# A change to a kernel

A Trainium2 kernel in raw Bass. Each change is traced through the code before it is run; then its result is given, and at the end why.

## The inputs

From the reference program:

~~~python
kernel_name = 'mk_cond_seq_d4_seqx_r8_79cba3'
~~~

The reference program's inputs, by name, type and shape:

~~~text
x: float32 [32, 128, 144]
cond_1152: float32 [32, 144]
L0_cond_P: float32 [144, 64]
L0_cond_W: float32 [2016, 144]
L0_cond_b: float32 [2016]
L1_cond_qkv_w: float32 [144, 432]
L1_cond_qkv_b: float32 [432]
L1_cond_proj_w: float32 [144, 144]
L1_cond_proj_b: float32 [144]
L1_cond_fc1_w: float32 [144, 576]
L1_cond_fc1_b: float32 [576]
L1_cond_fc2_w: float32 [576, 144]
L1_cond_fc2_b: float32 [144]
L1_cond_ada_w: float32 [144, 864]
L1_cond_ada_b: float32 [864]
L2_cond_g1: float32 [1]
L2_cond_g2: float32 [1]
L2_cond_qkv_w: float32 [432, 144]
L2_cond_qkv_b: float32 [432]
L2_cond_qg: float32 [1]
L2_cond_kg: float32 [1]
L2_cond_proj_w: float32 [144, 144]
L2_cond_proj_b: float32 [144]
L2_cond_fc1_w: float32 [576, 144]
L2_cond_fc1_b: float32 [576]
L2_cond_fc2_w: float32 [144, 576]
L2_cond_fc2_b: float32 [144]
L2_cond_ada_w: float32 [864, 144]
L2_cond_ada_b: float32 [864]
L3_cond_w_adaln: float32 [144, 864]
L3_cond_b_adaln: float32 [864]
L3_cond_w_qkv: float32 [144, 432]
L3_cond_b_qkv: float32 [432]
L3_cond_w_proj: float32 [144, 144]
L3_cond_b_proj: float32 [144]
L3_cond_w_gate: float32 [144, 4]
L3_cond_w1: float32 [4, 144, 576]
L3_cond_b1: float32 [4, 576]
L3_cond_w2: float32 [4, 576, 144]
L3_cond_b2: float32 [4, 144]
~~~

## The kernel

This version passes the check below. Parts that the changes do not touch are left out, as marked.

~~~python
from contextlib import ExitStack
import numpy as np
import concourse.bass as bass
from concourse import mybir
F32 = mybir.dt.float32
BF16 = mybir.dt.bfloat16
ACT = mybir.ActivationFunctionType
ALU = mybir.AluOpType
AX = mybir.AxisListType
P = 128
B = 32
T = 128
D = 144
DT = D - P
H = 16
DH = D // H
HID = 4 * D
MT = 5
HL = HID - 4 * P
R = 64
E = 4
L = 3
G = 4
PAIRS = B // 2
SLOT = 64
# ... lines 26 to 37 stand in the diff
    with ctx:
        def sb(name, shape, dt=F32):
            return ctx.enter_context(nc.sbuf_tensor(name, shape, dt))
        def sem(name):
            return ctx.enter_context(nc.semaphore(name))
        bank = [ctx.enter_context(nc.psum_tensor(f"bank{i}", [P, 512], F32)) for i in range(8)]
        x_all = sb("x_all", [P, B, D])
        gate_all = sb("gate_all", [P, 2, B, D])
        ident = sb("ident", [P, P])
        identb = sb("identb", [P, P], BF16)
        w_main = [sb(f"w_main{l}", [P, MAIN_W[l]]) for l in range(L)]
        w_tail = [sb(f"w_tail{l}", [DT + 1, TAIL_W[l]]) for l in range(L)]
        w_last = [sb(f"w_last{l}", [HL + 1, LAST_W[l]]) for l in range(L)]
        mod = sb("mod", [P, L, 4, B])
        modt = sb("modt", [DT, L, 4, B])
        mean_all = sb("mean_all", [P, B])
        rstd_all = sb("rstd_all", [P, B])
        var_all = sb("var_all", [P, B])
        stats = sb("stats", [P, 2, 6])
        aggr = sb("aggr", [P, 2, 2])
        mhalf = sb("mhalf", [P, 1])
# ... lines 59 to 62 left out
        w_in = [sem(f"w_in{l}") for l in range(L)]
        ones_ready = sem("ones_ready")
# ... lines 65 to 515 left out
        def variance(dve, rms, both, b, done, ms, count):
            if rms:
                nc.vector.scalar_tensor_tensor(out=both[:, 1:2], in0=both[:, 0:1], scalar=both[:, 0:1], in1=both[:, 1:2], op0=ALU.mult, op1=ALU.add).then_inc(ms, 1)
                dve.wait_ge(ms, count + 1)
                nc.vector.tensor_scalar(var_all[:, bass.ds(b, 1)], both[:, 1:2], 1e-24 / D, None, ALU.max).then_inc(done, 1)
            else:
                nc.vector.tensor_copy(mean_all[:, bass.ds(b, 1)], both[:, 0:1])
                nc.vector.tensor_scalar(var_all[:, bass.ds(b, 1)], both[:, 1:2], 1e-6, None, ALU.add).then_inc(done, 1)
        with ExitStack() as c:
# ... lines 525 to 559 left out
            with nc.Block() as block:
# ... lines 561 to 567 left out
                            nc.tensor.transpose(b_tp[0:DT, T:2 * T], hn[:, w, P:D], ident[:, :]).then_inc(S["ht_mm"], 1)
# ... lines 569 to 585 left out
                            nc.tensor.matmul(b_mm[:, 0:3 * D], ht1[:, w, :], w_tail[0][:, 0:3 * D], start=False, stop=True).then_inc(S["qkv_mm"], 1)
# ... lines 587 to 591 left out
                            nc.tensor.matmul(b_pj[:, 0:D], at1[:, u, :], w_tail[0][:, 3 * D:4 * D], start=False, stop=True).then_inc(S["proj_mm"], 1)
# ... lines 593 to 596 left out
                    def step(b, u, front=True, middle=True, sums=True, last=True):
                        w = 1 - u
                        if middle:
                            act.wait_ge(S["sub_done"], b + 1)
                            nc.scalar.activation(prob[:, u, :, :], score[:, u, :, :], ACT.Exp, scale=SM).then_inc(S["exp_done"], 1)
                        if front:
                            act.wait_ge(S["qkv_mm"], b + 2)
                            nc.scalar.copy(qkv[:, w, :], b_mm[:, 0:3 * D]).then_inc(S["qkv_done"], 1)
                        if last:
                            act.wait_ge(S["y_mm"], b - 1)
                            nc.scalar.copy(at0[:, u, :], b_ty[:, 0:T]).then_inc(S["y_done"], 1)
                            nc.scalar.copy(at1[0:DT, u, :], b_ty[0:DT, T:2 * T]).then_inc(S["y_done"], 1)
# ... lines 609 to 611 left out
                    def step(b, u, front=True, middle=True, sums=True, last=True):
                        w = 1 - u
                        if middle:
                            pool.wait_ge(S["exp_done"], b + 1)
                            if sums and last:
                                pool.wait_ge(S["pvsum_mm"], b - 1)
                            nc.gpsimd.tensor_tensor(pv_prod[:, u, :, :, :], prob[:, u, :, :].rearrange("p h k -> p k h").unsqueeze(3).to_broadcast([P, H, H, DH]),
                                                    qkv[:, u, 2 * D:3 * D].rearrange("p (k d) -> p k d", d=DH).unsqueeze(2).to_broadcast([P, H, H, DH]), ALU.mult).then_inc(S["pv_done"], 1)
                        if last:
                            pool.wait_ge(S["var_new"], b - 1)
                            nc.gpsimd.tensor_tensor(rstd_all[:, bass.ds(b - 2, 1)], var_all[:, bass.ds(b - 2, 1)], mhalf[:, :], ALU.pow).then_inc(S["rstd_new"], 1)
# ... lines 623 to 626 left out
                    def step(b, u, front=True, middle=True, sums=True, last=True):
                        if not sums:
                            return
                        w = 1 - u
                        sp.wait_ge(S["out_done"], b)
                        sp.dma_start(turned[b - 1].rearrange("h t d -> t h d"), out_h[:, w, :].rearrange("p (h d) -> p h d", d=DH)).then_inc(S["turn_out"], 16)
                        sp.wait_ge(S["turn_out"], b * 16)
                        sp.dma_start(y[:, w, :], turned[b - 1].rearrange("h t d -> (h t d)").rearrange("(p q) -> p q", q=D)).then_inc(S["turn_in"], 16)
                    drive(nc.sync, step)
                @block.vector
                def _(dve):
                    def step(b, u, front=True, middle=True, sums=True, last=True):
# ... lines 639 to 641 left out
                            nc.vector.tensor_scalar(hn[:, w, :], x_all[:, nb, :], mean_all[:, bass.ds(nb, 1)], rstd_all[:, bass.ds(nb, 1)], ALU.subtract, ALU.mult).then_inc(S["hn_done"], 1)
                        if middle:
                            dve.wait_ge(S["qkv_done"], b + 1)
                            heads = qkv[:, u, :].rearrange("p (s h d) -> p s h d", s=3, d=DH)
# ... lines 646 to 649 left out
                            nc.vector.tensor_scalar(ht0[:, w, :], b_tp[:, 0:T], mod[:, 0, 1, bass.ds(nb, 1)], mod[:, 0, 0, bass.ds(nb, 1)], ALU.mult, ALU.add).then_inc(S["ht_done"], 1)
                            nc.vector.tensor_scalar(ht1[0:DT, w, :], b_tp[0:DT, T:2 * T], modt[:, 0, 1, bass.ds(nb, 1)], modt[:, 0, 0, bass.ds(nb, 1)], ALU.mult, ALU.add).then_inc(S["ht_done"], 1)
# ... lines 652 to 668 left out
                            nc.vector.tensor_tensor(upd[:, u, :], b_pj[:, 0:D], gate_all[:, 0, pb, :], ALU.mult).then_inc(S["upd_done"], 1)
                            dve.wait_ge(S["upd_done"], b - 1)
                            nc.vector.tensor_tensor(x_all[:, pb, :], x_all[:, pb, :], upd[:, u, :], ALU.add).then_inc(S["x_new"], 1)
# ... lines 672 to 684 left out
                    nc.vector.memset(ht1[:, :, :], 1.0).then_inc(S["set"], 1)
                    nc.vector.memset(at1[:, :, :], 1.0).then_inc(S["set"], 1)
                    dve.wait_ge(S["set"], 2)
                    drive(nc.vector, step)
                    dve.wait_ge(S["var_new"], B)
                    dve.wait_ge(S["rsum_done"], B)
        if stop == 4:
            with nc.Block() as block:
                @block.sync
                def _(sp):
                    sp.dma_start(t["out"].rearrange("b t d -> t b d"), x_all[:, :, :]).then_inc(consts_in, 16)
                    sp.dma_start(t["dbg"][0:P, 0:B], mean_all[:, :]).then_inc(consts_in, 16)
                    sp.dma_start(t["dbg"][0:P, B:2 * B], rstd_all[:, :]).then_inc(consts_in, 16)
# ... lines 698 to 701 left out
        hn = sb("hn", [P, 2, D])
        ht0 = sb("ht0", [P, 2, T])
        ht1 = sb("ht1", [DT + 1, 2, T])
        qkvs = sb("qkvs", [P, 2, 3 * D])
        sq = sb("sq", [P, 2 * D])
        ssum = sb("ssum", [P, 2 * H])
        rq = sb("rq", [P, 2 * H])
        gq = sb("gq", [P, 2 * H])
        qk = sb("qk", [P, 2 * D])
        rest = sb("rest", [P, 2 * D])
        stack = sb("stack", [P, 2, H, SLOT], BF16)
# ... lines 713 to 741 stand in the diff
                for s in range(2):
                    nc.vector.tensor_scalar(gq[:, s * H:(s + 1) * H], gain[:, 2 + s:3 + s].to_broadcast([P, H]), DH ** 0.5, None, ALU.mult).then_inc(S["set_done"], 1)
                for c in range(2):
                    r = slice(SLOT * c, SLOT * c + H)
                    nc.vector.tensor_tensor(pick[r, :, :], ident[r, SLOT * c:SLOT * c + H:2].unsqueeze(2).to_broadcast([H, H // 2, T]),
                                            ident[r, SLOT * c + 1:SLOT * c + H:2].unsqueeze(2).to_broadcast([H, H // 2, T]), ALU.add).then_inc(S["set_done"], 1)
                dve.wait_ge(S["set_done"], 9)
                nc.vector.memset(va[:, :, :, DH:DH + 1], 1.0).then_inc(S["set_done"], 1)
                dve.wait_ge(S["set_done"], 10)
                for l in range(L):
                    dve.wait_ge(w_in[l], 48)
# ... lines 753 to 780 stand in the diff
                            for half in range(2):
                                if D_:
                                    pe.wait_ge(S["exp_done"], n * 4 - 2 + 2 * half)
                                for h in range(8 * half, 8 * half + 8):
                                    r = slice(SLOT * (h % 2), SLOT * (h % 2) + PIECES * DH)
                                    mm = nc.tensor.matmul(bank_hs[half][h % 2][:, (h % 8) // 2 * T:((h % 8) // 2 + 1) * T], qs[r, u, h // 2, :], ks[r, u, h // 2, :],
# ... lines 787 to 811 stand in the diff
                                pe.wait_ge(S["ks_done"], n + 1)
# ... lines 813 to 841 stand in the diff
                                pe.wait_ge(S["max_done"], 2 * n + 1 + half)
                                for h in range(8 * half, 8 * half + 8):
                                    r = SLOT * (h % 2)
                                    dst = bank_hs[half][h % 2][:, (h % 8) // 2 * T:((h % 8) // 2 + 1) * T]
# ... lines 846 to 860 stand in the diff
                            act.wait_ge(S["qkv_done"], n + 2)
                            src = qkvs[:, w, 0:2 * D]
                            if rms:
                                act.wait_ge(S["qkn_done"], n + 2)
                                src = qk[:, :]
                            src = src.rearrange("p (s h d) -> p s h d", s=2, d=DH)
                            for s in range(2):
# ... lines 868 to 896 stand in the diff
                            pieces = stack[:, :, :, 0:PIECES * DH].rearrange("p s h (c d) -> p s h c d", d=DH)
                            less = rest[:, :].rearrange("p (s h d) -> p s h d", s=2, d=DH)
                            pool.wait_ge(S["midp_done"], 2 * n + 4)
                            for s in range(2):
                                nc.gpsimd.tensor_tensor(pieces[:, s, :, 5 * s, :], less[:, s], pieces[:, s, :, 4, :], ALU.subtract).then_inc(S["low_done"], 1)
                        if A and rms:
                            pool.wait_ge(S["ssum_done"], 2 * n + 6)
# ... lines 904 to 917 stand in the diff
                            dve.wait_ge(S["s_mm"], 2 * n + 1 + half)
# ... lines 919 to 929 stand in the diff
                            if rms:
                                nc.vector.tensor_scalar(hn[:, u, :], x_all[:, b + 2, :], rstd_all[:, bass.ds(b + 2, 1)], gain[:, 0:1], ALU.mult, ALU.mult).then_inc(S["hn_done"], 1)
                            else:
                                nc.vector.tensor_scalar(hn[:, u, :], x_all[:, b + 2, :], mean_all[:, bass.ds(b + 2, 1)], rstd_all[:, bass.ds(b + 2, 1)], ALU.subtract, ALU.mult).then_inc(S["hn_done"], 1)
                        if B_ and rms:
# ... lines 935 to 953 stand in the diff
                            high, low = neg[:, :, 0:H:2], neg[:, :, 1:H:2]
                            nc.vector.tensor_scalar(high, top, -1.0, None, ALU.mult).then_inc(S["neg_done"], 1)
# ... lines 956 to 988 stand in the diff
            experts = E if l == 2 else 1
# ... lines 990 to 997 stand in the diff
                def tsb(name, shape, dt=F32):
                    return c.enter_context(nc.sbuf_tensor(f"m{l}_{name}", shape, dt))
                hn = tsb("hn", [P, G, D])
                h0 = tsb("h0", [P, 2, G * T])
                h1 = tsb("h1", [DT + 1, 2, G * T])
                hid = tsb("hid", [P, 2, MT, G * T])
                upd = tsb("upd", [P, G, D])
                st = tsb("st", [P, G, 6])
                ag = tsb("ag", [P, G, 2])
                lg = tsb("lg", [P, G, E])
                cmp = tsb("cmp", [P, G, E, E])
                cmp2 = tsb("cmp2", [P, G, E, E])
# ... lines 1010 to 1016 left out
                S = {k: sem(f"m{l}_" + k) for k in names}
                b_h0, b_h1, b_lg = bank[0], bank[1], bank[1]
# ... lines 1019 to 1027 left out
                def width(m):
                    return P if m < MT - 1 else HL
                with nc.Block() as block:
                    @block.tensor
                    def _(pe):
                        def step(g, u, front=True, products=True):
                            w = 1 - u
                            def fc1(e):
                                for m in range(MT):
                                    t_done = (g * experts + e) * MT + m
                                    if not isinstance(g, int) or t_done >= 4:
# ... lines 1039 to 1048 stand in the diff
                                    pe.wait_ge(S["upd_done"], (g * experts + e) * 2 + WARM2)
                                for s in range(G):
                                    for m in range(MT):
                                        k = P if m < MT - 1 else HL + 1
                                        wt = w_main[l][:, off2 + (e * 4 + m) * D:off2 + (e * 4 + m + 1) * D] if m < MT - 1 else w_last[l][:, e * D:(e + 1) * D]
                                        mm = nc.tensor.matmul(b_fc2[s // 2][:, (s % 2) * D:(s % 2 + 1) * D], hid[0:k, e % 2 if experts > 1 else u, m, s * T:(s + 1) * T], wt,
                                                              start=(m == 0), stop=(m == MT - 1))
                                    if s % 2:
                                        mm.then_inc(S["fc2_mm"], 1)
                            if products:
                                pe.wait_ge(S["h_done"], g * 2 * G + 2 * G)
                                fc1(0)
# ... lines 1061 to 1063 left out
                            if front:
                                pe.wait_ge(S["hn_done"], g * G + 2 * G)
                                for s in range(G):
                                    nc.tensor.transpose(b_h0[:, s * T:(s + 1) * T], hn[:, s, 0:P], ident[:, :])
                                for s in range(G):
                                    if s == 0 and l == 2 and products:
                                        pe.wait_ge(S["lg_done"], g + 1)
                                    mm = nc.tensor.transpose(b_h1[0:DT, s * T:(s + 1) * T], hn[:, s, P:D], ident[:, :])
                                mm.then_inc(S["h_mm"], 1)
                            if products:
                                fc2(experts - 1)
                            if front and l == 2:
                                pe.wait_ge(S["set"], 2)
# ... lines 1077 to 1083 stand in the diff
                            return (u * experts * MT + e * MT + m) % 4 if (2 * experts * MT) % 4 == 0 else (u * 2 + m) % 4
                        def b_fc1_of(j):
                            return b_fc1[j]
                        drive(nc.tensor, step)
                    @block.scalar
                    def _(act):
                        def step(g, u, front=True, products=True):
                            w = 1 - u
                            if products:
                                for e in range(experts):
                                    for m in range(MT):
                                        tile = (g * experts + e) * MT + m
                                        j = (u * experts * MT + e * MT + m) % 4 if (2 * experts * MT) % 4 == 0 else (u * 2 + m) % 4
                                        if m == 0:
                                            if experts > 1 and (not isinstance(g, int) or g * experts + e >= 2):
                                                act.wait_ge(S["set"], 2)
                                                act.wait_ge(S["fc2_mm"], (g * experts + e) * 2 - 2)
                                            elif experts == 1 and (not isinstance(g, int) or g >= 1):
                                                act.wait_ge(S["fc2_mm"], g * 2)
                                        act.wait_ge(S["fc1_mm"], tile + 1)
                                        nc.scalar.activation(hid[0:width(m), e % 2 if experts > 1 else u, m, :], b_fc1[j][0:width(m), :], gelu).then_inc(S["gelu_done"], 1)
                            if front and l == 2:
                                act.wait_ge(S["route"], g + 2)
                                nc.scalar.activation(wts[:, w, :, :], lg[:, :, :], ACT.Exp).then_inc(S["exp_done"], 1)
                        drive(nc.scalar, step)
                    @block.gpsimd
                    def _(pool):
                        def step(g, u, front=True, products=True):
                            if products:
                                pool.wait_ge(S["var_new"], g * G + G)
                                nc.gpsimd.tensor_tensor(rstd_all[:, bass.ds(g * G, G)], var_all[:, bass.ds(g * G, G)], mhalf[:, :].to_broadcast([P, G]), ALU.pow).then_inc(S["rstd_new"], 1)
# ... lines 1115 to 1118 left out
                    def _(sp):
# ... lines 1120 to 1122 left out
                            def step(g, u, front=True, products=True):
                                if products:
                                    sp.wait_ge(S["x_new"], g + 1)
                                    sp.dma_start(t["out"][bass.ds(g * G, G)].rearrange("b t d -> t b d"), x_all[:, bass.ds(g * G, G), :]).then_inc(S["stored"], 16)
# ... lines 1127 to 1129 left out
                    def _(dve):
                        def step(g, u, front=True, products=True):
# ... lines 1132 to 1138 left out
                                        nc.vector.tensor_scalar(hn[:, s, :], x_all[:, q, :], rstd_all[:, bass.ds(q, 1)], gain[:, 1:2], ALU.mult, ALU.mult).then_inc(S["hn_done"], 1)
                                    else:
                                        nc.vector.tensor_scalar(hn[:, s, :], x_all[:, q, :], mean_all[:, bass.ds(q, 1)], rstd_all[:, bass.ds(q, 1)], ALU.subtract, ALU.mult).then_inc(S["hn_done"], 1)
                            def take(e):
                                for half in range(2):
# ... lines 1144 to 1148 left out
                                    for s in range(2 * half, 2 * half + 2):
                                        src = b_fc2[half][:, (s % 2) * D:(s % 2 + 1) * D]
                                        if e == 0:
                                            if s == 0:
                                                dve.wait_ge(S["wts_done"], g + 1)
                                            mm = nc.vector.tensor_scalar(upd[:, s, :], src, wts[:, u, s, e:e + 1], None, ALU.mult)
# ... lines 1155 to 1177 left out
                                nc.vector.tensor_tensor(xs, xs, upd[:, :, :], ALU.add).then_inc(S["x_new"], 1)
# ... lines 1179 to 1233 left out
        def store_all(extra):
            with nc.Block() as block:
                @block.sync
                def _(sp):
# ... lines 1238 to 1257 left out
def lay_out(x):
    def wb(w, b):
        return np.concatenate([w, b[None]], 0)
    def fc2(w, b):
        main = w[:4 * P].reshape(4, P, D).transpose(1, 0, 2).reshape(P, 4 * D)
# ... lines 1263 to 1271 left out
    a["sign"] = np.concatenate([sign, sign], 0)
    a["ident"] = np.eye(P, dtype=np.float32)
    a["gains"] = np.concatenate([x["L2_cond_g1"], x["L2_cond_g2"], x["L2_cond_qg"], x["L2_cond_kg"]])
    a["ada"] = np.stack([wb(x["L1_cond_ada_w"], x["L1_cond_ada_b"]), wb(x["L2_cond_ada_w"].T, x["L2_cond_ada_b"]),
                         wb(x["L3_cond_w_adaln"], x["L3_cond_b_adaln"])])
    for l, (qkv, proj, fc1, f2) in enumerate((
        (wb(x["L1_cond_qkv_w"], x["L1_cond_qkv_b"]), wb(x["L1_cond_proj_w"], x["L1_cond_proj_b"]),
         [wb(x["L1_cond_fc1_w"], x["L1_cond_fc1_b"])], [fc2(x["L1_cond_fc2_w"], x["L1_cond_fc2_b"])]),
        (wb(x["L2_cond_qkv_w"].T, x["L2_cond_qkv_b"]), wb(x["L2_cond_proj_w"].T, x["L2_cond_proj_b"]),
         [wb(x["L2_cond_fc1_w"].T, x["L2_cond_fc1_b"])], [fc2(x["L2_cond_fc2_w"].T, x["L2_cond_fc2_b"])]),
        (wb(x["L3_cond_w_qkv"], x["L3_cond_b_qkv"]), wb(x["L3_cond_w_proj"], x["L3_cond_b_proj"]),
# ... lines 1283 to 1297 stand in the diff
    import concourse.bacc as bacc
    from concourse.bass_utils import run_bass_kernel_spmd
    nc = bacc.Bacc("TRN2", target_bir_lowering=False, num_devices=1)
    arrays = lay_out({k: np.asarray(v) for k, v in inputs.items()})
# ... lines 1302 to 1306 left out
~~~

## The check

Each version is built for the chip and then run in the instruction-level simulator with its race detector on. The run must end, and the outputs must be finite and agree with the reference within bounds. A version can fail by a data race, a semaphore race, a deadlock, NaN or inf, wrong values, a read of memory that it has not written, or a refusal by the build. The simulator fills memory that was never written with NaN and refuses most reads of bytes that still belong to an earlier tile. The race detector takes semaphore waits and drains, with what follows from them, as order. Queue order serves between TensorE's matmuls and transposes, except in the row-tile case below; on another engine it does not order a compute instruction's write after an earlier compute instruction's read, whatever the distance. It also counts as data races, when nothing orders them, two engines on one PSUM bank and 32-partition quadrant, reads included; two matmuls from different row tiles of one tiling mode into one bank and quadrant; and two Pool instructions in which different Q7 cores both read or both write the same 16 partitions, the cores being counted from each operand's start partition. A wait on an engine's compute instruction covers its earlier compute instructions. Most reads of SBUF or PSUM bytes last written under another tensor's name are refused, padding included.

## Change 1, to the kernel above

~~~diff
--- before.py
+++ after.py
@@ -26,12 +26,10 @@
 PIECES = 6
 DOUBLINGS = 10
 SM = DH ** -0.5
-PROJ_W = [D, 4 * D, 4 * D]
-PROJ_TAIL_W = [D, 0, 0]
 EXPERTS = [1, 1, E]
 GATE_W = [0, 0, E]
-MAIN_W = [3 * D + PROJ_W[l] + GATE_W[l] + EXPERTS[l] * (HID + 4 * D) for l in range(L)]
-TAIL_W = [3 * D + PROJ_TAIL_W[l] + GATE_W[l] + EXPERTS[l] * HID for l in range(L)]
+MAIN_W = [3 * D + D + GATE_W[l] + EXPERTS[l] * (HID + 4 * D) for l in range(L)]
+TAIL_W = [3 * D + D + GATE_W[l] + EXPERTS[l] * HID for l in range(L)]
 LAST_W = [D, D, E * D]
 def program(nc, t, stop=99):
     ctx = ExitStack()
@@ -713,29 +711,30 @@
         qs = sb("qs", [P, 2, H // 2, T], BF16)
         ks = sb("ks", [P, 2, H // 2, T], BF16)
         va = sb("va", [P, 2, H, 32])
-        ones = sb("ones", [P, 32])
         rmax = sb("rmax", [P, H])
         neg = sb("neg", [P, 2, SLOT], BF16)
         negt = sb("negt", [P, T], BF16)
         pick = sb("pick", [P, H // 2, T], BF16)
         pt = sb("pt", [P, 2, H, T])
-        recip = sb("recip", [P, 2, 2 * T])
         ot = sb("ot", [P, 4, T])
+        rsum = sb("rsum", [P, H])
+        at = sb("at", [P, 2, D])
+        at0 = sb("at0", [P, T])
+        at1 = sb("at1", [DT + 1, T])
         upd = sb("upd", [P, 2, D])
         names = ("hn_done ht_mm ht_done qkv_mm qkv_done square_done ssum_done rq_done qkn_done high_done va_done rest_done "
                  "midp_done low_done qs_mm qs_done ks_mm ks_done s_mm max_done neg_done negt_mm negt_done st_mm exp_done "
-                 "pv_mm recip_done ot_done proj_mm upd_done x_new stat_done aggr_done var_new rstd_new ms_done set_done").split()
+                 "pv_mm ot_done back_mm rsum_done at_done at_mm at_ev proj_mm upd_done x_new stat_done aggr_done var_new rstd_new ms_done set_done").split()
         S = {k: sem("a_" + k) for k in names}
         bank_hs = [bank[0:2], bank[2:4]]
-        b_t, b_mm, b_tp, b_pj = bank[4], bank[5], bank[6], bank[7]
-        b_pv = [b_pj, b_mm]
+        b_t, b_mm, b_tp, b_ov = bank[4], bank[5], bank[6], bank[7]
         tp16 = b_tp[:, :].bitcast(BF16).rearrange("p (c t) -> p c t", t=T)
         t16 = b_t[:, :].bitcast(BF16)
         with nc.Block() as block:
             @block.vector
             def _(dve):
                 nc.vector.memset(ht1[:, :, :], 1.0).then_inc(S["set_done"], 1)
-                nc.vector.memset(ones[:, :], 1.0).then_inc(S["set_done"], 1)
+                nc.vector.memset(at1[:, :], 1.0).then_inc(S["set_done"], 1)
                 nc.vector.memset(va[:, :, :, :], 0.0).then_inc(S["set_done"], 1)
                 nc.vector.memset(stack[:, :, :, :], 0.0).then_inc(S["set_done"], 1)
                 nc.vector.memset(neg[:, :, :], 0.0).then_inc(S["set_done"], 1)
@@ -753,28 +752,55 @@
         def attention(l):
             base = (l - 1) * B
             wq0, wq1 = w_main[l][:, 0:3 * D], w_tail[l][:, 0:3 * D]
-            wp = w_main[l][:, 3 * D:7 * D].rearrange("p (g d) -> p g d", d=D)
+            wp0, wp1 = w_main[l][:, 3 * D:4 * D], w_tail[l][:, 3 * D:4 * D]
             rms = l == 1
             def drive(eng, step):
-                step(-2, 0, B_=False, C=False, D_=False)
-                step(-1, 1, C=False, D_=False)
-                step(0, 0, D_=False)
-                step(1, 1)
-                with eng.Fori(0, (B - 4) // 2) as i:
-                    step(i * 2 + 2, 0)
-                    step(i * 2 + 3, 1)
+                step(-2, 0, B_=False, C=False, D_=False, F=False)
+                step(-1, 1, C=False, D_=False, F=False)
+                step(0, 0, D_=False, F=False)
+                step(1, 1, F=False)
+                step(2, 0)
+                step(3, 1)
+                with eng.Fori(0, (B - 6) // 2) as i:
+                    step(i * 2 + 4, 0)
+                    step(i * 2 + 5, 1)
                 step(B - 2, 0, A=False)
                 step(B - 1, 1, A=False, B_=False)
                 step(B, 0, A=False, B_=False, C=False)
+                step(B + 1, 1, A=False, B_=False, C=False, D_=False)
             with nc.Block() as block:
                 @block.sync
                 def _(sp):
                     load_gates(sp, 2 * l + 1)
                 @block.tensor
                 def _(pe):
-                    def step(b, u, A=True, B_=True, C=True, D_=True):
+                    def step(b, u, A=True, B_=True, C=True, D_=True, F=True):
                         n = b + base
                         w = 1 - u
+                        if A:
+                            pe.wait_ge(S["hn_done"], n + 3)
+                            if D_:
+                                pe.wait_ge(S["negt_done"], n)
+                            nc.tensor.transpose(b_t[:, 0:T], hn[:, u, 0:P], ident[:, :])
+                            nc.tensor.transpose(b_t[0:DT, T:2 * T], hn[:, u, P:D], ident[:, :]).then_inc(S["ht_mm"], 1)
+                        if D_:
+                            pe.wait_ge(S["va_done"], n)
+                            if F:
+                                pe.wait_ge(S["at_done"], n - 1)
+                            for h in range(H):
+                                if h % 8 == 0:
+                                    pe.wait_ge(S["exp_done"], n * 4 - 2 + h // 4)
+                                r = 32 * (h % 4)
+                                mm = nc.tensor.matmul(b_ov[r:r + 32, h // 4 * T:(h // 4 + 1) * T], va[:, w, h, :], pt[:, w, h, :], start=True, stop=True)
+                            mm.then_inc(S["pv_mm"], 1)
+                        if F:
+                            pe.wait_ge(S["at_done"], n - 1)
+                            if A:
+                                pe.wait_ge(S["ht_done"], 2 * n + 6)
+                            elif D_:
+                                pe.wait_ge(S["negt_done"], n)
+                            nc.tensor.transpose(b_t[:, 0:T], at[:, u, 0:P], ident[:, :])
+                            nc.tensor.transpose(b_t[0:DT, T:2 * T], at[:, u, P:D], ident[:, :]).then_inc(S["at_mm"], 1)
                         if C:
                             pe.wait_ge(S["qs_done"], n + 1)
                             pe.wait_ge(S["ks_done"], n + 1)
@@ -787,25 +813,32 @@
                                                           start=True, stop=True)
                                 mm.then_inc(S["s_mm"], 1)
                         if A:
-                            pe.wait_ge(S["hn_done"], n + 3)
-                            if D_:
-                                pe.wait_ge(S["negt_done"], n)
-                            nc.tensor.transpose(b_t[:, 0:T], hn[:, u, 0:P], ident[:, :])
-                            nc.tensor.transpose(b_t[0:DT, T:2 * T], hn[:, u, P:D], ident[:, :]).then_inc(S["ht_mm"], 1)
+                            pe.wait_ge(S["ht_done"], 2 * n + 6)
+                            if F:
+                                if not (isinstance(b, int) and b < 3):
+                                    pe.wait_ge(S["upd_done"], n - 2)
+                            elif B_:
+                                pe.wait_ge(S["qkv_done"], n + 2)
+                            nc.tensor.matmul(b_mm[:, 0:3 * D], ht0[:, u, :], wq0, start=True, stop=False)
+                            nc.tensor.matmul(b_mm[:, 0:3 * D], ht1[:, u, :], wq1, start=False, stop=True).then_inc(S["qkv_mm"], 1)
                         if D_:
-                            pe.wait_ge(S["va_done"], n)
-                            pe.wait_ge(S["exp_done"], n * 4)
-                            for half in range(2):
-                                if half == 0 and not (isinstance(b, int) and b < 2):
-                                    pe.wait_ge(S["upd_done"], n - 1)
-                                if half == 1 and B_:
-                                    pe.wait_ge(S["qkv_done"], n + 2)
-                                for h in range(8 * half, 8 * half + 8):
-                                    r = 32 * (h % 4)
-                                    c = (h % 8) // 4 * T
-                                    nc.tensor.matmul(b_pv[half][r:r + 32, c:c + T], va[:, w, h, :], pt[:, w, h, :], start=True, stop=True)
-                                    mm = nc.tensor.matmul(b_pv[half][r:r + 32, 2 * T + c:3 * T + c], ones[:, :], pt[:, w, h, :], start=True, stop=True)
-                                mm.then_inc(S["pv_mm"], 1)
+                            pe.wait_ge(S["ot_done"], n)
+                            for g in range(4):
+                                mm = nc.tensor.transpose(b_ov[:, g * T:(g + 1) * T], ot[:, g, :], ident[:, :])
+                            mm.then_inc(S["back_mm"], 1)
+                        if F:
+                            pe.wait_ge(S["at_ev"], 2 * n - 2)
+                            if A:
+                                pe.wait_ge(S["qkv_done"], n + 3)
+                            nc.tensor.matmul(b_mm[:, 0:D], at0[:, :], wp0, start=True, stop=False)
+                            nc.tensor.matmul(b_mm[:, 0:D], at1[:, :], wp1, start=False, stop=True).then_inc(S["proj_mm"], 1)
+                        if C:
+                            pe.wait_ge(S["neg_done"], 2 * n + 2)
+                            if F:
+                                pe.wait_ge(S["at_ev"], 2 * n - 2)
+                            elif A:
+                                pe.wait_ge(S["ht_done"], 2 * n + 6)
+                            nc.tensor.transpose(t16[:, 0:T], neg[:, :, :].rearrange("p c s -> p (c s)"), identb[:, :]).then_inc(S["negt_mm"], 1)
                         if B_:
                             pe.wait_ge(S["low_done"], 2 * n + 4)
                             if C:
@@ -813,29 +846,6 @@
                             for c in range(8):
                                 mm = nc.tensor.transpose(tp16[:, c, :], stack[:, 0, 2 * c:2 * c + 2, :].rearrange("p h s -> p (h s)"), identb[:, :])
                             mm.then_inc(S["qs_mm"], 1)
-                        if C:
-                            pe.wait_ge(S["neg_done"], 2 * n + 2)
-                            if A:
-                                pe.wait_ge(S["ht_done"], 2 * n + 6)
-                            nc.tensor.transpose(t16[:, 0:T], neg[:, :, :].rearrange("p c s -> p (c s)"), identb[:, :]).then_inc(S["negt_mm"], 1)
-                        if A:
-                            pe.wait_ge(S["ht_done"], 2 * n + 6)
-                            if D_:
-                                pe.wait_ge(S["ot_done"], 2 * n)
-                            elif B_:
-                                pe.wait_ge(S["qkv_done"], n + 2)
-                            nc.tensor.matmul(b_mm[:, 0:3 * D], ht0[:, u, :], wq0, start=True, stop=False)
-                            nc.tensor.matmul(b_mm[:, 0:3 * D], ht1[:, u, :], wq1, start=False, stop=True).then_inc(S["qkv_mm"], 1)
-                        if D_:
-                            pe.wait_ge(S["ot_done"], 2 * n)
-                            for g in range(4):
-                                mm = nc.tensor.matmul(b_pj[:, 0:D], ot[:, g, :], wp[:, g, :], start=(g == 0), stop=(g == 3))
-                            mm.then_inc(S["proj_mm"], 1)
-                        if B_:
-                            pe.wait_ge(S["qs_done"], n + 2)
-                            for c in range(8):
-                                mm = nc.tensor.transpose(tp16[:, c, :], stack[:, 1, 2 * c:2 * c + 2, :].rearrange("p h s -> p (h s)"), identb[:, :])
-                            mm.then_inc(S["ks_mm"], 1)
                         if C:
                             pe.wait_ge(S["negt_done"], n + 1)
                             for half in range(2):
@@ -846,15 +856,20 @@
                                     nc.tensor.matmul(dst, ks[r:r + PIECES * DH, u, h // 2, :], qs[r:r + PIECES * DH, u, h // 2, :], start=True, stop=False)
                                     mm = nc.tensor.matmul(dst, pick[r:r + H, h // 2, :], negt[r:r + H, :], start=False, stop=True)
                                 mm.then_inc(S["st_mm"], 1)
+                        if B_:
+                            pe.wait_ge(S["qs_done"], n + 2)
+                            for c in range(8):
+                                mm = nc.tensor.transpose(tp16[:, c, :], stack[:, 1, 2 * c:2 * c + 2, :].rearrange("p h s -> p (h s)"), identb[:, :])
+                            mm.then_inc(S["ks_mm"], 1)
                     drive(nc.tensor, step)
                 @block.scalar
                 def _(act):
-                    def step(b, u, A=True, B_=True, C=True, D_=True):
+                    def step(b, u, A=True, B_=True, C=True, D_=True, F=True):
                         n = b + base
                         w = 1 - u
                         if C:
                             if not (isinstance(b, int) and b < 2):
-                                act.wait_ge(S["pv_mm"], 2 * n - 2)
+                                act.wait_ge(S["pv_mm"], n - 1)
                             act.wait_ge(S["qkv_done"], n + 1)
                             nc.scalar.copy(va[:, u, :, 0:DH], qkvs[:, u, 2 * D:3 * D].rearrange("p (h d) -> p h d", d=DH)).then_inc(S["va_done"], 1)
                         if B_:
@@ -868,29 +883,37 @@
                                 dst = stack[:, s, :, 0:PIECES * DH].rearrange("p h (c d) -> p h c d", d=DH)
                                 dst = dst[:, :, 1::2, :] if s == 0 else dst[:, :, 0:3, :]
                                 nc.scalar.copy(dst, src[:, s].unsqueeze(2).to_broadcast([P, H, 3, DH])).then_inc(S["high_done"], 1)
+                        if D_:
+                            act.wait_ge(S["pv_mm"], n)
+                            nc.scalar.copy(ot[:, :, :].rearrange("p g t -> p (g t)"), b_ov[:, :]).then_inc(S["ot_done"], 1)
+                        if B_:
                             act.wait_ge(S["rest_done"], n + 2)
                             less = rest[:, :].rearrange("p (s h d) -> p s h d", s=2, d=DH)
                             for s in range(2):
                                 dst = stack[:, s, :, 0:PIECES * DH].rearrange("p h (c d) -> p h c d", d=DH)
                                 dst = dst[:, :, 2::2, :] if s == 0 else dst[:, :, 3:5, :]
                                 nc.scalar.copy(dst, less[:, s].unsqueeze(2).to_broadcast([P, H, 2, DH])).then_inc(S["midp_done"], 1)
+                        if F:
+                            act.wait_ge(S["at_mm"], n - 1)
+                            nc.scalar.copy(at0[:, :], b_t[:, 0:T]).then_inc(S["at_ev"], 1)
+                            nc.scalar.copy(at1[0:DT, :], b_t[0:DT, T:2 * T]).then_inc(S["at_ev"], 1)
                         if A:
                             act.wait_ge(S["qkv_mm"], n + 3)
                             nc.scalar.copy(qkvs[:, u, :], b_mm[:, 0:3 * D]).then_inc(S["qkv_done"], 1)
                             if rms:
                                 act.wait_ge(S["qkv_done"], n + 3)
                                 nc.scalar.activation(sq[:, :], qkvs[:, u, 0:2 * D], ACT.Square).then_inc(S["square_done"], 1)
-                        if B_:
-                            act.wait_ge(S["ks_mm"], n + 2)
-                            nc.scalar.copy(ks[:, w, :, :], tp16).then_inc(S["ks_done"], 1)
                         if C:
                             for c in range(4):
                                 act.wait_ge(S["st_mm"], 2 * n + 1 + c // 2)
                                 nc.scalar.activation(pt[:, u, 8 * (c // 2) + c % 2:8 * (c // 2) + 8:2, :], bank[c][:, :].rearrange("p (h t) -> p h t", t=T), ACT.Exp, scale=SM).then_inc(S["exp_done"], 1)
+                        if B_:
+                            act.wait_ge(S["ks_mm"], n + 2)
+                            nc.scalar.copy(ks[:, w, :, :], tp16).then_inc(S["ks_done"], 1)
                     drive(nc.scalar, step)
                 @block.gpsimd
                 def _(pool):
-                    def step(b, u, A=True, B_=True, C=True, D_=True):
+                    def step(b, u, A=True, B_=True, C=True, D_=True, F=True):
                         n = b + base
                         w = 1 - u
                         if B_:
@@ -904,14 +927,14 @@
                             nc.gpsimd.tensor_tensor(ssum[:, :], ssum[:, :], mhalf[:, :].to_broadcast([P, 2 * H]), ALU.pow).then_inc(S["rq_done"], 1)
                             pool.wait_ge(S["rq_done"], 2 * n + 5)
                             nc.gpsimd.tensor_tensor(rq[:, :], ssum[:, :], gq[:, :], ALU.mult).then_inc(S["rq_done"], 1)
-                        if D_:
-                            pool.wait_ge(S["var_new"], n)
-                            nc.gpsimd.tensor_tensor(rstd_all[:, bass.ds(b - 1, 1)], var_all[:, bass.ds(b - 1, 1)], mhalf[:, :], ALU.pow).then_inc(S["rstd_new"], 1)
+                        if F:
+                            pool.wait_ge(S["var_new"], n - 1)
+                            nc.gpsimd.tensor_tensor(rstd_all[:, bass.ds(b - 2, 1)], var_all[:, bass.ds(b - 2, 1)], mhalf[:, :], ALU.pow).then_inc(S["rstd_new"], 1)
                     drive(nc.gpsimd, step)
                     pool.wait_ge(S["rstd_new"], base + B)
                 @block.vector
                 def _(dve):
-                    def step(b, u, A=True, B_=True, C=True, D_=True):
+                    def step(b, u, A=True, B_=True, C=True, D_=True, F=True):
                         n = b + base
                         w = 1 - u
                         def row_max(half):
@@ -919,11 +942,6 @@
                             for c in range(2):
                                 mm = nc.vector.tensor_reduce(rmax[:, 8 * half + c:8 * half + 8:2], bank_hs[half][c][:, :].rearrange("p (h t) -> p h t", t=T), AX.X, ALU.max)
                             mm.then_inc(S["max_done"], 1)
-                        def over_sums(half):
-                            dve.wait_ge(S["pv_mm"], 2 * n - 1 + half)
-                            nc.vector.reciprocal(recip[:, half, :], b_pv[half][:, 2 * T:4 * T]).then_inc(S["recip_done"], 1)
-                            dve.wait_ge(S["recip_done"], 2 * n - 1 + half)
-                            nc.vector.tensor_tensor(ot[:, 2 * half:2 * half + 2, :].rearrange("p g t -> p (g t)"), b_pv[half][:, 0:2 * T], recip[:, half, :], ALU.mult).then_inc(S["ot_done"], 1)
                         if A:
                             if not (isinstance(b, int) and b < 0):
                                 dve.wait_ge(S["ht_mm"], n + 1)
@@ -935,19 +953,18 @@
                             dve.wait_ge(S["rq_done"], 2 * n + 4)
                             nc.vector.tensor_tensor(qk[:, :].rearrange("p (g d) -> p g d", d=DH), qkvs[:, w, 0:2 * D].rearrange("p (g d) -> p g d", d=DH),
                                                     rq[:, :].unsqueeze(2).to_broadcast([P, 2 * H, DH]), ALU.mult).then_inc(S["qkn_done"], 1)
-                        if C:
-                            row_max(0)
+                        if A:
+                            dve.wait_ge(S["ht_mm"], n + 3)
+                            nc.vector.tensor_scalar(ht0[:, u, :], b_t[:, 0:T], mod[:, l, 1, bass.ds(b + 2, 1)], mod[:, l, 0, bass.ds(b + 2, 1)], ALU.mult, ALU.add).then_inc(S["ht_done"], 1)
+                            nc.vector.tensor_scalar(ht1[0:DT, u, :], b_t[0:DT, T:2 * T], modt[:, l, 1, bass.ds(b + 2, 1)], modt[:, l, 0, bass.ds(b + 2, 1)], ALU.mult, ALU.add).then_inc(S["ht_done"], 1)
                         if B_:
                             dve.wait_ge(S["high_done"], 2 * n + 4)
                             src = qk[:, :] if rms else qkvs[:, w, 0:2 * D]
                             pieces = stack[:, :, :, 0:PIECES * DH].rearrange("p s h (c d) -> p s h c d", d=DH)
                             nc.vector.tensor_tensor(rest[:, :].rearrange("p (s h d) -> p s h d", s=2, d=DH), src.rearrange("p (s h d) -> p s h d", s=2, d=DH),
                                                     pieces[:, :, :, 1, :], ALU.subtract).then_inc(S["rest_done"], 1)
-                        if A:
-                            dve.wait_ge(S["ht_mm"], n + 3)
-                            nc.vector.tensor_scalar(ht0[:, u, :], b_t[:, 0:T], mod[:, l, 1, bass.ds(b + 2, 1)], mod[:, l, 0, bass.ds(b + 2, 1)], ALU.mult, ALU.add).then_inc(S["ht_done"], 1)
-                            nc.vector.tensor_scalar(ht1[0:DT, u, :], b_t[0:DT, T:2 * T], modt[:, l, 1, bass.ds(b + 2, 1)], modt[:, l, 0, bass.ds(b + 2, 1)], ALU.mult, ALU.add).then_inc(S["ht_done"], 1)
                         if C:
+                            row_max(0)
                             row_max(1)
                             dve.wait_ge(S["max_done"], 2 * n + 2)
                             top = rmax[:, :].rearrange("p (j c) -> p c j", c=2)
@@ -956,33 +973,35 @@
                             dve.wait_ge(S["neg_done"], 2 * n + 1)
                             nc.vector.scalar_tensor_tensor(out=low, in0=top, scalar=-1.0, in1=high, op0=ALU.mult, op1=ALU.subtract).then_inc(S["neg_done"], 1)
                         if D_:
-                            over_sums(0)
+                            heads = b_ov[:, :].rearrange("p (h s) -> p h s", s=32)
+                            dve.wait_ge(S["back_mm"], n)
+                            nc.vector.reciprocal(rsum[:, :], heads[:, :, DH]).then_inc(S["rsum_done"], 1)
+                            dve.wait_ge(S["rsum_done"], n)
+                            nc.vector.tensor_tensor(at[:, w, :].rearrange("p (h d) -> p h d", d=DH), heads[:, :, 0:DH], rsum[:, :].unsqueeze(2).to_broadcast([P, H, DH]), ALU.mult).then_inc(S["at_done"], 1)
                         if C:
                             dve.wait_ge(S["negt_mm"], n + 1)
                             nc.vector.tensor_copy(negt[:, :], t16[:, 0:T]).then_inc(S["negt_done"], 1)
-                        if D_:
-                            over_sums(1)
-                        if B_:
-                            dve.wait_ge(S["qs_mm"], n + 2)
-                            nc.vector.tensor_copy(qs[:, w, :, :], tp16).then_inc(S["qs_done"], 1)
-                        if D_:
-                            dve.wait_ge(S["proj_mm"], n)
-                            nc.vector.tensor_tensor(upd[:, w, :], b_pj[:, 0:D], gate_all[:, 0, b - 1, :], ALU.mult).then_inc(S["upd_done"], 1)
-                            dve.wait_ge(S["upd_done"], n)
-                            nc.vector.tensor_tensor(x_all[:, b - 1, :], x_all[:, b - 1, :], upd[:, w, :], ALU.add).then_inc(S["x_new"], 1)
-                            dve.wait_ge(ones_ready, 1)
-                            dve.wait_ge(S["x_new"], n)
-                            nc.vector.bn_stats(stats[:, w, :], x_all[:, b - 1, :]).then_inc(S["stat_done"], 1)
-                            dve.wait_ge(ones_ready, 1)
-                            dve.wait_ge(S["stat_done"], n)
-                            nc.vector.bn_aggr(aggr[:, w, :], stats[:, w, :]).then_inc(S["aggr_done"], 1)
-                            dve.wait_ge(S["aggr_done"], n)
-                            variance(dve, rms, aggr[:, w], b - 1, S["var_new"], S["ms_done"], b - 1)
                         if A and rms:
                             dve.wait_ge(S["square_done"], n + 3)
                             nc.vector.tensor_reduce(ssum[:, :], sq[:, :].rearrange("p (g d) -> p g d", d=DH), AX.X, ALU.add).then_inc(S["ssum_done"], 1)
                             dve.wait_ge(S["ssum_done"], 2 * n + 5)
                             nc.vector.tensor_scalar(ssum[:, :], ssum[:, :], 1e-24, None, ALU.max).then_inc(S["ssum_done"], 1)
+                        if B_:
+                            dve.wait_ge(S["qs_mm"], n + 2)
+                            nc.vector.tensor_copy(qs[:, w, :, :], tp16).then_inc(S["qs_done"], 1)
+                        if F:
+                            dve.wait_ge(S["proj_mm"], n - 1)
+                            nc.vector.tensor_tensor(upd[:, u, :], b_mm[:, 0:D], gate_all[:, 0, b - 2, :], ALU.mult).then_inc(S["upd_done"], 1)
+                            dve.wait_ge(S["upd_done"], n - 1)
+                            nc.vector.tensor_tensor(x_all[:, b - 2, :], x_all[:, b - 2, :], upd[:, u, :], ALU.add).then_inc(S["x_new"], 1)
+                            dve.wait_ge(ones_ready, 1)
+                            dve.wait_ge(S["x_new"], n - 1)
+                            nc.vector.bn_stats(stats[:, u, :], x_all[:, b - 2, :]).then_inc(S["stat_done"], 1)
+                            dve.wait_ge(ones_ready, 1)
+                            dve.wait_ge(S["stat_done"], n - 1)
+                            nc.vector.bn_aggr(aggr[:, u, :], stats[:, u, :]).then_inc(S["aggr_done"], 1)
+                            dve.wait_ge(S["aggr_done"], n - 1)
+                            variance(dve, rms, aggr[:, u], b - 2, S["var_new"], S["ms_done"], b - 2)
                     drive(nc.vector, step)
                     dve.wait_ge(S["var_new"], base + B)
         def mlp(l):
@@ -990,8 +1009,7 @@
             phase = 2 * l + 1
             rms = l == 1
             gelu = ACT.Gelu if l == 0 else ACT.Gelu_apprx_tanh
-            off = 3 * D + PROJ_W[l] + GATE_W[l]
-            offt = 3 * D + PROJ_TAIL_W[l] + GATE_W[l]
+            off = 3 * D + D + GATE_W[l]
             off2 = off + experts * HID
             groups = B // G
             with ExitStack() as c:
@@ -1039,10 +1057,9 @@
                                         pe.wait_ge(S["set"], 2)
                                         pe.wait_ge(S["gelu_done"], t_done - 3 + WARM)
                                     o = off + e * HID + m * P
-                                    ot = offt + e * HID + m * P
                                     dst = b_fc1_of(t_done_mod(g, u, e, m))[0:width(m), :]
                                     nc.tensor.matmul(dst, w_main[l][:, o:o + width(m)], h0[:, u, :], start=True, stop=False)
-                                    nc.tensor.matmul(dst, w_tail[l][:, ot:ot + width(m)], h1[:, u, :], start=False, stop=True).then_inc(S["fc1_mm"], 1)
+                                    nc.tensor.matmul(dst, w_tail[l][:, o:o + width(m)], h1[:, u, :], start=False, stop=True).then_inc(S["fc1_mm"], 1)
                             def fc2(e):
                                 pe.wait_ge(S["gelu_done"], (g * experts + e + 1) * MT + WARM)
                                 if not isinstance(g, int) or g or e:
@@ -1077,7 +1094,7 @@
                                 pe.wait_ge(S["h_done"], g * 2 * G + 4 * G)
                                 for s in range(G):
                                     nc.tensor.matmul(b_lg[:, s * E:(s + 1) * E], h0[:, w, s * T:(s + 1) * T], w_main[2][:, off - E:off], start=True, stop=False)
-                                    mm = nc.tensor.matmul(b_lg[:, s * E:(s + 1) * E], h1[:, w, s * T:(s + 1) * T], w_tail[2][:, offt - E:offt], start=False, stop=True)
+                                    mm = nc.tensor.matmul(b_lg[:, s * E:(s + 1) * E], h1[:, w, s * T:(s + 1) * T], w_tail[2][:, off - E:off], start=False, stop=True)
                                 mm.then_inc(S["lg_mm"], 1)
                         WARM = WARM2 = 0
                         def t_done_mod(g, u, e, m):
@@ -1283,15 +1300,9 @@
          [wb(x["L3_cond_w_gate"], np.zeros(E, np.float32))] + [wb(x["L3_cond_w1"][e], x["L3_cond_b1"][e]) for e in range(E)],
          [fc2(x["L3_cond_w2"][e], x["L3_cond_b2"][e]) for e in range(E)]),
     )):
-        if l == 0:
-            proj_main, proj_tail = proj[:P], proj[P:]
-        else:
-            spread = np.zeros((4, 32, 4, D), np.float32)
-            spread[:, :DH] = proj[:D].reshape(4, 4, DH, D).transpose(1, 2, 0, 3)
-            spread[0, DH, 0] = proj[D]
-            proj_main, proj_tail = spread.reshape(P, 4 * D), proj[P:, :0]
-        a[f"main{l}"] = np.concatenate([qkv[:P], proj_main] + [w[:P] for w in fc1] + [m for m, _ in f2], 1)
-        a[f"tail{l}"] = np.concatenate([qkv[P:], proj_tail] + [w[P:] for w in fc1], 1)
+        first = np.concatenate([qkv, proj] + fc1, 1)
+        a[f"main{l}"] = np.concatenate([first[:P]] + [m for m, _ in f2], 1)
+        a[f"tail{l}"] = first[P:]
         a[f"last{l}"] = np.concatenate([m for _, m in f2], 1)
     return {k: np.ascontiguousarray(v) for k, v in a.items()}
 def kernel(**inputs):
~~~

### Trace

1. The hunks, in order.
 - Width constants: `PROJ_W`/`PROJ_TAIL_W` go; every layer has D projection columns in `MAIN_W` and `TAIL_W`.
 - Buffers: `ones` and `recip` go; `rsum`, `at`, `at0`, `at1` come. Semaphores `back_mm rsum_done at_done at_mm at_ev` come, `recip_done` goes. Bank 7 becomes `b_ov`; bank 5 (`b_mm`) now carries both qkv and the projection. `at1` is memset instead of `ones`.
 - `drive`: new stage F, two batches behind; loop starts at 4; added step B+1.
 - PE: stages reordered; PV into bank 7, transposes back into bank 7, `at` transposes into bank 4, projection into bank 5.
 - ACT: `ot` copy of bank 7, `at0`/`at1` copies of bank 4, `ks` copy moved last.
 - Pool: rstd moves to index b-2 under F.
 - DVE: `over_sums` goes; reciprocal and product read `b_ov`; update moves to F and reads `b_mm`.
 - mlp and `lay_out`: offsets and packed weights follow the widths.

2. Weights. `first = np.concatenate([qkv, proj] + fc1, 1)` has 145 rows: 128 go to main and 17 to tail. `wp1` is 17 by 144 against `at1` of 17 rows, and row 16 of `at1` stays 1.0, meeting the bias row. Offset `3 * D + D + GATE_W[l]` fits both main and tail. Per partition, the new buffers take 64+1152+512+512 = 2240 bytes against 128+2048 removed, and the weights shrink on balance. Closed.

3. Setup count. Five memsets, two `gq` writes and two `pick` writes make 9, as `dve.wait_ge(S["set_done"], 9)` needs. `at1[DT]` is written before its first read.

4. Is the layout after the transpose back right? Head h sits at partitions 32(h%4) and columns (h//4)·128 of `b_ov`. After four 128 by 128 transposes it is at column 32h+s, matching `rearrange("p (h s) -> p h s", s=32)`. Column DH of `va` is 1.0, so `heads[:, :, DH]` is the sum. Each product has only one PSUM input. PV uses K=128 and M=32, so these are column tiles of one full row tile. Closed.

5. Bank 7 reuse. PV at b waits `at_done` n-1, the product of step b-1; at b=1 there is no earlier user in this block. The ACT copy waits `pv_mm` n; the back transposes wait `ot_done` n; DVE waits `back_mm` n. Closed.

6. Bank 4 reuse, middle step b=10, base 0. The hn transposes wait `negt_done` 10 (step 9). The `at` transposes wait `ht_done` 26 (this step). The neg transpose waits `at_ev` 18 (this step). In the tail, step 31 takes the `elif D_` wait on `negt_done`, and step 33 follows step 32's `at_ev` wait in PE order. Closed.

7. Buffers `at`, `at0`, `at1`. Step b writes `at[:, w]` after `back_mm` n, which follows the previous PE reader (step b-1) in PE order. `at0` and `at1` are rewritten after `at_mm`, which follows the projection of step b-1. `pt` and `va` are rewritten after `pv_mm` n-1. All close.

8. Can the new order deadlock? In one full step PE needs: `hn_done`; previous exps; `ht_done`, whose DVE work needs only `ht_mm` and earlier results; `ot_done`, behind the high copies; `at_ev`, behind `rest_done`, which DVE now issues before `row_max`; `qkv_done`; `neg_done`, needing the scores already issued; `low_done`; `negt_done`, behind `back_mm`, already issued; `qs_done`. DVE's `square_done` wait needs the qkv matmul, issued earlier. No cycle appears.

9. Bank 5, start. At b=2 F is true and `b < 3`, so neither the `upd_done` nor the `elif B_` wait is emitted. Is step 1's `qkvs` copy ordered before the qkv matmul of step 2? PV at step 2 waits `exp_done` 6 and 8, which are exps of ACT step 1, issued after that copy; a wait on them covers it. Closed. From b=3, `pe.wait_ge(S["upd_done"], n - 2)` orders DVE's previous read, and the projection waits `qkv_done` n+3. Middle trips hold.

10. Bank 5, tail. The `upd_done` wait stands only under `if A:`, and A is false from b=30. Does the projection at b=30 still follow the update of step 29? ACT at 30 waits `rest_done` before its `at0` copy, since B_ is true. That DVE instruction follows the step 29 update, and PE waits `at_ev` 58. Ordered, by way of B_.

11. At b=31, l=1 (n=31), A and B_ are both false. DVE's read in step 30 is `nc.vector.tensor_tensor(upd[:, u, :], b_mm[:, 0:D], ...)`, which makes `upd_done` 29. PE's write in step 31 is `nc.tensor.matmul(b_mm[:, 0:D], at0[:, :], wp0, start=True, stop=False)`. PE waits passed beforehand:
 - `at_done` 30, `negt_done` 31, `qs_done` 32: all DVE instructions of step 30 that precede its F block.
 - `va_done`, `ks_done`, `exp_done`, `ot_done`, `at_ev` 60: ACT instructions.

12. Does ACT carry the order indirectly? At 31 its chain waits `pv_mm` 30, `qkv_done` 32, `pv_mm` 31 and `at_mm` 30, all from PE or ACT itself. With B_ false there is no `rest_done` or `qkn_done` wait. Step 30's exps wait `st_mm`, behind `negt_done`; the `ks` copy waits `ks_mm`, behind `qs_done`. Nothing reaches past the `qs` copy in DVE's queue, and `qs` is issued directly before F. `neg_done` and `max_done` of step 31, which would cover the update, are waited for after the projection.

13. So the PE write of bank 5 and the DVE read of bank 5 have no order, on the same columns. The PSUM page of the Trainium skill says software must guard a bank and quadrant against two engines. The same gap recurs at 32, where `at_done` 31 and `negt_done` 32 precede the update of step 31, and at 33, where `at_done` 32 precedes the update of step 32. All lines of these PE, ACT and DVE steps are printed.

14. Weighing. Layout, start-up, slot reuse and liveness hold; middle trips on bank 5 are guarded. The tail lost the update wait because it was put under A. DVE would usually finish its short read in time, so values might survive, but between these two engines the detector counts only semaphore waits and drains, with what follows from them, as order. The forecast is a data race on `b_mm`, first at step 31 of the first `attention` block.

Verdict before the run: it fails with a data race (chance of passing: 5 in 100).

### Result

The version failed with a data race.

~~~text
PsumBankConflict: PSUM bank conflict (core 0): PE WRITE(bank5) and the earlier DVE READ(bank5) both use PSUM bank 5, partitions 0-31, and nothing orders them: the earlier instruction is DVE instruction #2871 and engine PE is only synchronized with DVE instructions through #2870.
Prior Instruction I-7690 : DVE TensorTensor wait:S[a_proj_mm]>=29 out=[dt.float32@upd_set:[[288, 128], [1, 144]]] in=[dt.float32@bank5_set:[[512, 128], [1, 144]], dt.float32@gate_all_set+4032:[[9216, 128], [1, 144]]] op=AluOpType.mult  update:S[a_upd_done]++1
Current Instruction I-6823 :  PE Matmult wait:S[a_at_ev]>=60 out=[dt.float32@bank5_set:[[512, 128], [1, 144]]] in=[dt.float32@w_main1_set+432:[[1728, 128], [1, 144]], dt.float32@at0_set:[[128, 128], [1, 128]]] start_tensor_calc=True stop_tensor_calc=False tile_size=(128, 128) tile_position=(0, 0) 
~~~

## Trying a fix

Steps 11 to 13 found this fault. DVE #2871 reads `bank5` for `upd` after `a_proj_mm` 29, in step 30; PE, synchronized only through #2870, writes it after `a_at_ev` 60, in step 31. The projection needs its own wait on `upd_done` `n - 2` wherever A is false.

~~~diff
--- before.py
+++ after.py
@@ -831,4 +831,6 @@
                             if A:
                                 pe.wait_ge(S["qkv_done"], n + 3)
+                            else:
+                                pe.wait_ge(S["upd_done"], n - 2)
                             nc.tensor.matmul(b_mm[:, 0:D], at0[:, :], wp0, start=True, stop=False)
                             nc.tensor.matmul(b_mm[:, 0:D], at1[:, :], wp1, start=False, stop=True).then_inc(S["proj_mm"], 1)
~~~

F of step b makes `upd_done` n-1, so n-2 is the previous step's update. At steps 31, 32 and 33 the new wait orders the bank 5 read first; at 30 it states what `rest_done` already gave. That update needs only the previous `proj_mm`, so no cycle arises, and this step's increment follows the projection. Bank 4, bank 7 and the `aggr` slots recount cleanly. The main risk is a fault that the race hid. Chance of passing: 88 in 100.

The patched version passed the check.

The run confirms that the wait on `upd_done` orders the bank 5 read before the next projection and that no second fault shows; the patched version was not run on a chip. The patch cures the fault. At step 30 the wait only repeats order already there, so "wherever A is false" overstates the need. No part of the change is given up. The same `else` serves both `attention` blocks. In DVE's queue the update also stands behind the waits of its own step, on `back_mm` among others, so it needs more than `proj_mm`; none of these depends on the next projection, so there is still no cycle.

## Why change 1 failed

The deciding rule is the checker's, stated under the check: two engines on one PSUM bank and quadrant need an order. The PSUM page of the Trainium skill makes a simultaneous TensorE write and VectorE read there a hardware error with bad data. Before the change, PE waited `upd_done` `n - 1` under `D_` before reusing `b_pj`. Whether the two would meet in time on a chip was not tested; between the wait on `qs_done` 32 and the projection, PE issues the scores and the transposes back of step 31.

The trace in hindsight. Step 11 decided it, by listing the waits that PE passes before the step 31 projection; step 12 closed the indirect route through ACT. Step 10 holds too: step 30 is ordered by way of `B_`.

Step 13's recurrences at 32 and 33 follow from the code, but the failing run stopped at 31, so they were not seen in a run. In the patched version the waits there are for 30 and 31. Its pass also fits steps 5 to 9, on slot reuse, liveness and the start of bank 5.

To carry over. When a change makes two pipeline stages share a PSUM bank or another buffer, check the drain steps one by one: a reuse wait placed under one stage's flag disappears when that stage ends, and indirect order through another stage may last only one step longer.
